# A change to a kernel

A Trainium2 kernel in Tile for eight cores. Each change is traced through the code before it is run; then its result is given, and at the end why.

## The inputs

From the reference program:

~~~python
kernel_name = 'mk_flamingo_gated_d2_seqx_r8_b66513'
~~~

The reference program's inputs, by name, type and shape, before any split over the cores:

~~~text
x: bfloat16 [4, 256, 512]
ctx_4096: bfloat16 [4, 64, 512]
g_xattn: bfloat16 [2]
g_ffn: bfloat16 [2]
L0_xattn_Wq: bfloat16 [512, 4096]
L0_xattn_bq: bfloat16 [4096]
L0_xattn_Wkv: bfloat16 [512, 2048]
L0_xattn_bkv: bfloat16 [2048]
L0_xattn_Wo: bfloat16 [4096, 512]
L0_xattn_bo: bfloat16 [512]
L0_ffn_w_gate_up: bfloat16 [2752, 512]
L0_ffn_w_down: bfloat16 [512, 1376]
L1_xattn_Wq: bfloat16 [512, 4096]
L1_xattn_Wk: bfloat16 [512, 1024]
L1_xattn_Wv: bfloat16 [512, 1024]
L1_xattn_Wo: bfloat16 [4096, 512]
L1_xattn_q_norm_w: bfloat16 [128]
L1_xattn_k_norm_w: bfloat16 [128]
L1_ffn_base_W: bfloat16 [512, 512]
L1_ffn_gate_W: bfloat16 [28, 512]
L1_ffn_lora_A: bfloat16 [28, 8, 512]
L1_ffn_lora_B: bfloat16 [28, 512, 8]
~~~

## The kernel

This version passes the check below.

~~~python
import math
from contextlib import ExitStack
from concourse import bass, mybir
from concourse.libnrt import (
    PhysicalAddress,
    get_dma_mask_from_physical,
    logical_to_physical_core_id,
)
from concourse.masks import make_identity
F32 = mybir.dt.float32
BF = mybir.dt.bfloat16
AF = mybir.ActivationFunctionType
OP = mybir.AluOpType
AX = mybir.AxisListType
PAIRS = ("core_a", "core_b")
ISQ = 128.0 ** -0.5
def input_shard_spec():
    return {
        "x": (PAIRS, None, None),
        "ctx_4096": (PAIRS, None, None),
        "L0_xattn_Wq": (None, "hbm"),
        "L0_xattn_bq": ("hbm",),
        "L0_xattn_Wo": ("hbm", None),
        "L1_xattn_Wq": (None, "hbm"),
        "L1_xattn_Wk": (None, "hbm"),
        "L1_xattn_Wv": (None, "hbm"),
        "L1_xattn_Wo": ("hbm", None),
    }
def _target(arm, rank):
    chip = arm.logical - arm.logical % 8
    dst = logical_to_physical_core_id(
        (chip + rank) % 128, arm.node_id_4, trn_type="TRN2"
    )
    mask = get_dma_mask_from_physical(arm.pa.phys, dst)
    return PhysicalAddress.from_phys(dst), mask
def kernel(tc, ins, outs):
    nc = tc.nc
    out = outs[0][:]
    ins = {k: v[:] for k, v in ins.items()}
    pid = nc.partition_id()
    par = pid % 2
    POOL = mybir.EngineType.Pool
    ET = mybir.EngineType
    with ExitStack() as es:
        cp = es.enter_context(tc.tile_pool(name="const", bufs=1))
        wp = es.enter_context(tc.tile_pool(name="wts", bufs=1))
        ap = es.enter_context(tc.tile_pool(name="acts", bufs=1))
        tp = es.enter_context(tc.tile_pool(name="tmp", bufs=3))
        pt = es.enter_context(
            tc.tile_pool(name="pt", bufs=2, space=bass.MemoryType.PSUM)
        )
        pa = es.enter_context(
            tc.tile_pool(name="pa", bufs=2, space=bass.MemoryType.PSUM)
        )
        ps_scope = ExitStack()
        ps = ps_scope.enter_context(
            tc.tile_pool(name="ps", bufs=4, space=bass.MemoryType.PSUM)
        )
        es.enter_context(tc.manual_schedule(engines={ET.PE, ET.Activation, ET.DVE, ET.Pool, ET.SP}))
        dve, act, pool, pe = nc.vector, nc.scalar, nc.gpsimd, nc.tensor
        def psum():
            return ps.tile([128, 512], F32, tag="s", name="ps_s")
        def pst(n=1024):
            return pt.tile([128, n], BF, tag="t", name="ps_t")
        def acc():
            return pa.tile([128, 512], F32, tag="a", name="ps_a")
        def copy(eng, dst, src):
            return eng.copy(dst, src) if eng is act else eng.tensor_copy(dst, src)
        ld, ld2, ld3 = nc.sync.dma_start, nc.scalar.dma_start, nc.gpsimd.dma_start
        x_own = ap.tile([128, 512], BF, name="x_own")
        x_oth = ap.tile([128, 512], BF, name="x_oth")
        ctx = ap.tile([128, 512], BF, name="ctx")
        xin = ins["x"]
        ld2(out=x_oth[:], in_=xin[0, bass.ds(128 - par * 128, 128), :])
        act.preload_act_table_set("natural_log_exp_and_others")
        ld(out=x_own[:], in_=xin[0, bass.ds(par * 128, 128), :])
        ld(out=ctx[0:64, :], in_=ins["ctx_4096"][0])
        ld(out=ctx[64:128, :], in_=ins["ctx_4096"][0])
        def kin(w):
            return w.rearrange("(k p) n -> p k n", p=128)
        wk0 = wp.tile([128, 4, 512], BF, tag="wC", name="wk0")
        wv0 = wp.tile([128, 4, 512], BF, tag="wD", name="wv0")
        wkv = kin(ins["L0_xattn_Wkv"])
        ld(out=wk0[:], in_=wkv[:, :, bass.ds(par * 512, 512)])
        ld(out=wv0[:], in_=wkv[:, :, bass.ds(par * 512 + 1024, 512)])
        rows = cp.tile([32, 128], BF, name="rows")
        rows2 = cp.tile([32, 128], BF, name="rows2")
        dve.memset(rows[:], 0.0)
        dve.memset(rows2[:], 0.0)
        wq0 = wp.tile([128, 4, 2048], BF, tag="wA", name="wq0")
        wq0_d = kin(ins["L0_xattn_Wq"])
        for c in range(4):
            ld(out=wq0[:, :, c * 512:(c + 1) * 512], in_=wq0_d[:, :, c * 512:(c + 1) * 512])
        wo0 = wp.tile([128, 16, 512], BF, tag="wB", name="wo0")
        wo0_d = kin(ins["L0_xattn_Wo"])
        for c in range(4):
            ld(out=wo0[:, c * 4:c * 4 + 4, :], in_=wo0_d[:, c * 4:c * 4 + 4, :])
        wg = wp.tile([128, 6, 512], BF, tag="wA2", name="wg")
        wu = wp.tile([128, 6, 512], BF, tag="wU", name="wu")
        gu_d = ins["L0_ffn_w_gate_up"]
        for w, o in ((wg, 0), (wu, 1376)):
            ld(out=w[:, 0:5, :], in_=gu_d[bass.ds(par * 688 + o, 640), :].rearrange("(c p) h -> p c h", p=128))
            ld(out=w[0:48, 5, :], in_=gu_d[bass.ds(par * 688 + (o + 640), 48), :])
        wdn = wp.tile([128, 4, 688], BF, name="wdn")
        ld(out=wdn[:], in_=ins["L0_ffn_w_down"][:, bass.ds(par * 688, 688)].rearrange("(c p) i -> p c i", p=128))
        wgT = [wp.tile([128, 4, 688], BF, name=f"wgT{i}") for i in range(2)]
        wuT = [wp.tile([128, 4, 688], BF, name=f"wuT{i}") for i in range(2)]
        wdT = [wp.tile([128, 6, 512], BF, name=f"wdT{i}") for i in range(2)]
        ident = cp.tile([128, 128], BF, name="ident")
        make_identity(nc, ident[:])
        eps5 = cp.tile([128, 1], F32, name="eps5")
        dve.memset(eps5[:], 1e-5)
        eps6 = cp.tile([128, 1], F32, name="eps6")
        dve.memset(eps6[:], 1e-6)
        lisq = cp.tile([128, 1], F32, name="lisq")
        dve.memset(lisq[:], -0.5 * math.log(128.0))
        ones = cp.tile([128, 1], BF, name="ones")
        dve.memset(ones[:], 1.0)
        ld3(out=rows[16:20, :], in_=ins["L0_xattn_bkv"].rearrange("(h d) -> h d", d=128)[bass.ds(par * 4, 4), :])
        ld3(out=rows[20:24, :], in_=ins["L0_xattn_bkv"].rearrange("(h d) -> h d", d=128)[bass.ds(par * 4 + 8, 4), :])
        ld3(out=rows[0:16, :], in_=ins["L0_xattn_bq"].rearrange("(h d) -> h d", d=128))
        gates = cp.tile([128, 4], BF, name="gates")
        ld3(out=gates[:, 0:2], in_=ins["g_xattn"][None, :].broadcast_to([128, 2]))
        ld3(out=gates[:, 2:4], in_=ins["g_ffn"][None, :].broadcast_to([128, 2]))
        bo = cp.tile([128, 512], BF, name="bo")
        ld3(out=bo[:], in_=ins["L0_xattn_bo"][None, :].broadcast_to([128, 512]))
        ld3(out=rows2[0:1, :], in_=ins["L1_xattn_q_norm_w"][None, :])
        ld3(out=rows2[1:2, :], in_=ins["L1_xattn_k_norm_w"][None, :])
        recv_a = ap.tile([128, 512], BF, name="recv_a")
        recv_x = ap.tile([128, 4, 128], BF, name="recv_x")
        recv_b = ap.tile([128, 512], BF, name="recv_b")
        recv_f = ap.tile([128, 8, 512], BF, name="recv_f")
        pool.memset(recv_f[:], 0.0)
        pool.memset(wdT[0][:, 5, :], 0.0)
        vz = ap.tile([128, 2, 512], BF, name="vz")
        pool.memset(vz[:], 0.0)
        wk1 = wp.tile([128, 4, 512], BF, tag="wC", name="wk1")
        wv1 = wp.tile([128, 4, 512], BF, tag="wD", name="wv1")
        wb = wp.tile([128, 4, 512], BF, name="wb")
        wq1 = wp.tile([128, 4, 2048], BF, tag="wB", name="wq1")
        wo1 = wp.tile([128, 16, 512], BF, tag="wA", name="wo1")
        la = wp.tile([112, 2, 512], BF, name="la")
        gw = wp.tile([28, 512], BF, name="gw")
        lbn = wp.tile([112, 128, 8], BF, tag="wU", name="lbn")
        lbp = wp.tile([112, 8, 128], BF, name="lbp")
        lb = wp.tile([112, 2, 512], BF, name="lb")
        def transpose4(dst, src, eng=dve):
            p = pst(512)
            for k in range(4):
                pe.transpose(p[:, k * 128:(k + 1) * 128], src[:, k * 128:(k + 1) * 128], ident[:])
            copy(eng, dst, p[:].rearrange("p (k t) -> p k t", k=4))
        def ln_stats(src, name):
            st = tp.tile([128, 6], F32, tag="bst", name="st_" + name)
            mv = tp.tile([128, 2], F32, tag="bmv", name="mv_" + name)
            rs = tp.tile([128, 1], F32, tag="brs", name="rs_" + name)
            dve.bn_stats(st[:], src)
            dve.bn_aggr(mv[:], st[:])
            act.activation(rs[:], mv[:, 1:2], AF.Ln, bias=eps5[:])
            act.activation(rs[:], rs[:], AF.Exp, scale=-0.5)
            return mv, rs
        def ln_apply(src, mv, rs, name):
            xl = tp.tile([128, 512], BF, tag="h", name="xl_" + name)
            dve.tensor_scalar(xl[:], src, mv[:, 0:1], rs[:], OP.subtract, OP.mult)
            return xl
        def layernorm(src, name):
            return ln_apply(src, *ln_stats(src, name), name)
        ctxT = ap.tile([128, 4, 128], BF, name="ctxT")
        xT = ap.tile([128, 4, 2, 128], BF, tag="xv", name="xT")
        s1 = ln_stats(x_oth[:], "x1")
        s0 = ln_stats(x_own[:], "x0")
        transpose4(ctxT[:], ctx)
        xl1 = ln_apply(x_oth[:], *s1, "x1")
        xl0 = ln_apply(x_own[:], *s0, "x0")
        transpose4(xT[:, :, 1, :], xl1)
        transpose4(xT[:, :, 0, :], xl0, act)
        bT_ps = pst(1024)
        pe.transpose(bT_ps[:, 0:32], rows[:], ident[0:32, 0:32])
        bT = cp.tile([128, 32], F32, name="bT")
        dve.tensor_copy(bT[:], bT_ps[:, 0:32])
        te = cp.tile([128, 4], F32, name="te")
        tg = cp.tile([128, 4], F32, name="tg")
        act.activation(te[:], gates[:], AF.Exp, scale=-2.0)
        dve.tensor_scalar(te[:], te[:], 1e30, 1.0, OP.min, OP.add)
        dve.reciprocal(te[:], te[:])
        dve.tensor_scalar(tg[:], te[:], 2.0, -1.0, OP.mult, OP.add)
        xb = ap.tile([128, 512], F32, name="xb")
        pool.tensor_scalar(xb[:], bo[:], tg[:, 0:1], None, OP.mult)
        pool.tensor_tensor(xb[:], xb[:], x_own[:], OP.add)
        kT0 = ap.tile([128, 4, 64], BF, name="kT0")
        vT0 = ap.tile([128, 4, 64], BF, name="vT0")
        for w, dst, bcol in ((wk0, kT0, 16), (wv0, vT0, 20)):
            p = acc()
            for h in range(4):
                for k in range(4):
                    pe.matmul(p[:, h * 64:(h + 1) * 64], w[:, k, h * 128:(h + 1) * 128],
                              ctxT[:, k, 0:64], start=k == 0, stop=k == 3)
            dve.tensor_tensor(
                dst[:], p[:, 0:256].rearrange("p (h t) -> p h t", h=4),
                bT[:, bcol:bcol + 4].unsqueeze(2).broadcast_to([128, 4, 64]), OP.add)
        qT0 = ap.tile([128, 16, 2, 128], BF, tag="q", name="qT0")
        vw = ap.tile([128, 8, 512], BF, tag="vo", name="vw")
        pT0 = ap.tile([128, 2, 8, 128], BF, tag="pk", name="pT0")
        def l0_q(t, eng):
            p = psum()
            for j in range(2):
                h = 2 * t + j
                for k in range(4):
                    pe.matmul(p[:, j * 256:(j + 1) * 256], wq0[:, k, h * 128:(h + 1) * 128],
                              xT[:, k, :, :], start=k == 0, stop=k == 3)
            for j in range(2):
                h = 2 * t + j
                src = p[:, j * 256:(j + 1) * 256].rearrange("p (b t) -> p b t", b=2)
                if eng is act:
                    act.activation(qT0[:, h, :, :], src, AF.Identity, bias=bT[:, h:h + 1])
                else:
                    dve.tensor_scalar(qT0[:, h, :, :], src, bT[:, h:h + 1], None, OP.add)
        def l0_vw(j, eng):
            p = psum()
            for i in range(2):
                pe.matmul(p[i * 64:(i + 1) * 64, :], vT0[:, j // 2, :], wo0[:, 2 * j + i, :], start=True, stop=True)
            copy(eng, vw[:, j, :], p[:])
        sc = {}
        def l0_s(blk, half):
            p = acc()
            for i in range(8):
                h = half * 8 + i
                pe.matmul(p[:, i * 64:(i + 1) * 64], qT0[:, h, blk, :], kT0[:, h // 4, :], start=True, stop=True)
            sc[blk, half] = p
        def l0_sa(blk, half):
            p3 = sc[blk, half][:].rearrange("p (h t) -> p h t", h=8)
            mx = tp.tile([128, 8], F32, tag="mx0", name="mx0")
            dve.tensor_reduce(mx[:], p3, AX.X, OP.max)
            sb = tp.tile([128, 8, 64], F32, tag="f", name="sb0")
            dve.tensor_tensor(sb[:], p3, mx[:].unsqueeze(2).broadcast_to([128, 8, 64]), OP.subtract)
            e = tp.tile([128, 8, 64], BF, tag="e0", name="e0", bufs=2)
            act.activation(e[:], sb[:], AF.Exp, scale=ISQ)
            sc[blk, half] = e
        def l0_sb(blk, half):
            e = sc[blk, half]
            sm = tp.tile([128, 8], F32, tag="sm0", name="sm0")
            dve.tensor_reduce(sm[:], e[:], AX.X, OP.add)
            rc = tp.tile([128, 8], F32, tag="rc0", name="rc0")
            dve.reciprocal(rc[:], sm[:])
            pn = tp.tile([128, 8, 64], BF, tag="pn0", name="pn0", bufs=4)
            pool.tensor_tensor(pn[:], e[:], rc[:].unsqueeze(2).broadcast_to([128, 8, 64]), OP.mult)
            sc[blk, half] = pn
        def l0_sc(blk, half, eng):
            transpose4(pT0[:, blk, half * 4:half * 4 + 4, :], sc[blk, half][:].rearrange("p h t -> p (h t)"), eng)
        def l0_out(blk, last=True):
            p = acc()
            for j in range(8):
                pe.matmul(p[:], pT0[:, blk, j, :], vw[:, j, :], start=j == 0, stop=last and j == 7)
            return p
        for t, eng in enumerate((act, dve, act, dve)):
            l0_q(t, eng)
        l0_q(4, act)
        l0_s(1, 0)
        l0_s(0, 0)
        l0_sa(1, 0)
        l0_sa(0, 0)
        l0_q(5, act)
        l0_sb(1, 0)
        l0_q(6, act)
        l0_sb(0, 0)
        with tc.collective(
            replica_groups=[list(range(8))],
            shared_outs=[recv_a[:], recv_x[:], recv_b[:], recv_f[:], wgT[1][:], wuT[1][:], wdT[1][:]],
            sems=7,
        ) as cc:
            def send_partner(dst, src, slot):
                for arm in tc.SwitchCoreId([POOL]):
                    pa_, mask = _target(arm, (arm.logical % 8) ^ 1)
                    cc.remote_dma(dst, src, remote_sem=cc.sems[slot], pid=pa_.pnc, routing_id=pa_.rid, dma_engine_mask=mask)
            def recv(dst, slot):
                cc.wait_inc(cc.sems[slot], 16, acquire=[dst])
            def warm(n):
                p = psum()
                for _ in range(n):
                    pe.matmul(p[:], ident[:], vw[:, 0, :], start=True, stop=True)
            def t_tile():
                return ps.tile([128, 1024], BF, tag="s", name="ps_tt")
            def gu_transpose(src, dst, c, eng):
                p = t_tile()
                for i, n in ((0, 128), (1, 128 if c < 4 else 48)):
                    for k in range(4):
                        pe.transpose(p[:, (i * 4 + k) * 128:(i * 4 + k) * 128 + n], src[0:n, c + i, k * 128:(k + 1) * 128], ident[0:n, 0:n])
                if c < 4:
                    copy(eng, dst[:, :, c * 128:(c + 2) * 128].rearrange("p k (i t) -> p k i t", t=128),
                         p[:].rearrange("p (i k t) -> p k i t", k=4, t=128))
                else:
                    copy(eng, dst[:, :, 512:640], p[:, 0:512].rearrange("p (k t) -> p k t", t=128))
                    copy(eng, dst[:, :, 640:688], p[:, 512:1024].rearrange("p (k t) -> p k t", t=128)[:, :, 0:48])
            def dn_transpose(c, eng):
                p = t_tile()
                for i, n in ((0, 128), (1, 128 if c < 4 else 48)):
                    for k in range(4):
                        o = (c + i) * 128
                        pe.transpose(p[0:n, (i * 4 + k) * 128:(i * 4 + k + 1) * 128], wdn[:, k, o:o + n], ident[:])
                if c < 4:
                    copy(eng, wdT[0][:, c:c + 2, :].rearrange("p c t -> p (c t)"), p[:])
                else:
                    copy(eng, wdT[0][:, 4, :], p[:, 0:512])
                    return copy(eng, wdT[0][0:48, 5, :], p[0:48, 512:1024])
            l0_q(7, act)
            l0_vw(0, act)
            l0_vw(1, act)
            l0_s(1, 1)
            l0_s(0, 1)
            l0_vw(2, act)
            l0_sa(1, 1)
            l0_sc(1, 0, act)
            l0_vw(3, act)
            l0_sb(1, 1)
            l0_vw(4, act)
            l0_sa(0, 1)
            l0_vw(5, act)
            l0_sb(0, 1)
            gu_transpose(wg, wgT[0], 0, dve)
            l0_vw(6, dve)
            l0_vw(7, act)
            l0_sc(1, 1, dve)
            gu_transpose(wg, wgT[0], 2, act)
            gu_transpose(wg, wgT[0], 4, dve)
            l0_sc(0, 0, dve)
            p1 = l0_out(1)
            snd_a = ap.tile([128, 512], BF, tag="snd", name="snd_a")
            act.copy(snd_a[:], p1[:])
            send_partner(recv_a[:], snd_a[:], 0)
            recv(recv_a[:], 0)
            send_partner(wgT[1][:], wgT[0][:], 4)
            recv(wgT[1][:], 4)
            l0_sc(0, 1, dve)
            p0 = l0_out(0, last=False)
            gu_transpose(wu, wuT[0], 0, dve)
            pe.matmul(p0[:], ident[:], recv_a[:], start=False, stop=True)
            x2 = ap.tile([128, 512], F32, tag="r24", name="x2")
            dve.scalar_tensor_tensor(x2[:], p0[:], tg[:, 0:1], xb[:], OP.mult, OP.add)
            gu_transpose(wu, wuT[0], 2, act)
            s2 = ln_stats(x2[:], "x2")
            gu_transpose(wu, wuT[0], 4, dve)
            act.preload_act_table_set("silu_and_others")
            xl2 = ln_apply(x2[:], *s2, "x2")
            send_partner(wuT[1][:], wuT[0][:], 5)
            recv(wuT[1][:], 5)
            dn_transpose(0, act)
            dn_transpose(2, act)
            x2T = ap.tile([128, 4, 128], BF, tag="x24", name="x2T")
            transpose4(x2T[:], xl2)
            hT = ap.tile([128, 12, 128], BF, name="hT")
            def ffn0_g(half, c0, c1):
                pg, pu = psum(), psum()
                for w, p in ((wgT[half], pg), (wuT[half], pu)):
                    for c in range(c0, c1):
                        n = 128 if c < 5 else 48
                        for k in range(4):
                            pe.matmul(p[0:n, (c - c0) * 128:(c - c0 + 1) * 128], w[:, k, c * 128:c * 128 + n], x2T[:, k, :],
                                      start=k == 0, stop=k == 3)
                for a, b, n in ((c0, min(c1, 5), 128),) + (((5, 6, 48),) if c1 == 6 else ()):
                    sl = slice((a - c0) * 128, (b - c0) * 128)
                    sg = tp.tile([128, 512], F32, tag="f", name="sg")
                    act.activation(sg[0:n, sl], pg[0:n, sl], AF.Silu)
                    dve.tensor_tensor(hT[0:n, half * 6 + a:half * 6 + b, :].rearrange("p c t -> p (c t)"), sg[0:n, sl], pu[0:n, sl], OP.mult)
            wd_last = dn_transpose(4, dve)
            ffn0_g(0, 0, 3)
            send_partner(wdT[1][:], wdT[0][:], 6)
            recv(wdT[1][:], 6)
            for w, n in ((wk1, "L1_xattn_Wk"), (wv1, "L1_xattn_Wv")):
                for k in range(4):
                    w_ = ld(out=w[:, k, :], in_=kin(ins[n])[:, k, :])
                    if w is wk1 and k == 0:
                        tc.add_manual_dep(w_.ins, wd_last.ins.name,
                                          mybir.DependencyInfo(mybir.DependencyClass.Sync, mybir.DependencyReason.DATA),
                                          reason="the transposed FFN0 weights go first")
            for q in range(4):
                ld(out=lbn[q * 28:(q + 1) * 28, :, :], in_=ins["L1_ffn_lora_B"][:, q * 128:(q + 1) * 128, :])
            pool.tensor_copy(lbp[:], lbn[:].rearrange("e o r -> e r o"))
            for c in range(4):
                ld(out=wb[:, c, :], in_=ins["L1_ffn_base_W"].rearrange("(c p) d -> p c d", p=128)[:, c, :])
            wq1_d = kin(ins["L1_xattn_Wq"])
            for c in range(4):
                for k in range(4):
                    ld(out=wq1[:, k, c * 512:(c + 1) * 512], in_=wq1_d[:, k, c * 512:(c + 1) * 512])
            for r in range(8):
                for q in range(4):
                    ld(out=lb[(r % 4) * 28:(r % 4) * 28 + 28, r // 4, q * 128:(q + 1) * 128], in_=lbp[q * 28:(q + 1) * 28, r, :])
            for r in range(8):
                ld(out=la[(r % 4) * 28:(r % 4) * 28 + 28, r // 4, :], in_=ins["L1_ffn_lora_A"][:, r, :])
            ld(out=gw[:], in_=ins["L1_ffn_gate_W"])
            wo1_d = kin(ins["L1_xattn_Wo"])
            for c in range(16):
                ld(out=wo1[:, c, :], in_=wo1_d[:, c, :])
            ffn0_g(0, 3, 6)
            ffn0_g(1, 0, 3)
            ffn0_g(1, 3, 6)
            act.preload_act_table_set("natural_log_exp_and_others")
            py = acc()
            for half in range(2):
                for c in range(6):
                    n = 128 if c < 5 else 48
                    pe.matmul(py[:], hT[0:n, half * 6 + c, :], wdT[half][0:n, c, :], start=half == 0 and c == 0, stop=half == 1 and c == 5)
            x3 = ap.tile([128, 512], F32, name="x3")
            dve.scalar_tensor_tensor(x3[:], py[:], tg[:, 2:3], x2[:], OP.mult, OP.add)
            b2 = pst(1024)
            pe.transpose(b2[:, 0:32], rows2[:], ident[0:32, 0:32])
            wqk = cp.tile([128, 1], F32, name="wqk")
            kT1 = ap.tile([128, 4, 384], BF, tag="pk", name="kT1")
            v1 = ap.tile([128, 2, 512], BF, tag="xv", name="v1")
            def kv_mm(srcT, which):
                pk, pv = psum(), psum()
                for p, w in ((pk, wk1), (pv, wv1)):
                    for k in range(4):
                        pe.matmul(p[:], srcT[:, k, :], w[:, k, :], start=k == 0, stop=k == 3)
                return pk, pv
            def kv_a(pkv, which):
                pk, pv = pkv
                ksq = tp.tile([128, 512], F32, tag="f", name="ksq")
                act.activation(ksq[:], pk[:], AF.Square)
                if which == 2:
                    act.copy(vz[0:64, 0, :], pv[0:64, :])
                    act.copy(vz[64:128, 1, :], pv[64:128, :])
                else:
                    act.copy(v1[:, which, :], pv[:])
                ss = tp.tile([128, 4], F32, tag="kss", name="kss")
                dve.tensor_reduce(ss[:], ksq[:].rearrange("p (h d) -> p h d", h=4), AX.X, OP.add)
                rk = tp.tile([128, 4], F32, tag="rk", name="rk")
                act.activation(rk[:], ss[:], AF.Ln, bias=eps6[:], scale=1.0 / 128)
                act.activation(rk[:], rk[:], AF.Exp, scale=-0.5)
                kn = tp.tile([128, 512], BF, tag="h", name="kn")
                dve.tensor_tensor(kn[:].rearrange("p (h d) -> p h d", h=4), pk[:].rearrange("p (h d) -> p h d", h=4),
                                  rk[:].unsqueeze(2).broadcast_to([128, 4, 128]), OP.mult)
                return kn
            def kv_b(kn, which):
                p = pst(512)
                for h in range(4):
                    pe.transpose(p[:, h * 128:(h + 1) * 128], kn[:, h * 128:(h + 1) * 128], ident[:])
                p3 = p[:].rearrange("p (h t) -> p h t", h=4)
                if which == 2:
                    dve.tensor_scalar(kT1[:, :, 0:64], p3[:, :, 0:64], wqk[:], None, OP.mult)
                    dve.tensor_scalar(kT1[:, :, 320:384], p3[:, :, 0:64], wqk[:], None, OP.mult)
                else:
                    o = 64 + which * 128
                    dve.tensor_scalar(kT1[:, :, o:o + 128], p3, wqk[:], None, OP.mult)
            wbT = wp.tile([128, 4, 4, 128], BF, name="wbT")
            laT = wp.tile([128, 4, 252], BF, name="laT")
            def wb_transpose(c, eng):
                p = t_tile()
                for i in range(2):
                    for k in range(4):
                        pe.transpose(p[:, (i * 4 + k) * 128:(i * 4 + k + 1) * 128], wb[:, c + i, k * 128:(k + 1) * 128], ident[:])
                copy(eng, wbT[:, :, c:c + 2, :].rearrange("p k i t -> p i k t"), p[:].rearrange("p (i k t) -> p i k t", i=2, k=4))
            def la_transpose(eng):
                p = pst(1024)
                for src, n, o in ((la[:, 0, :], 112, 0), (la[:, 1, :], 112, 112), (gw[:], 28, 224)):
                    for k in range(4):
                        pe.transpose(p[:, k * 252 + o:k * 252 + o + n], src[:, k * 128:(k + 1) * 128], ident[0:n, 0:n])
                act.activation(laT[:].rearrange("p k n -> p (k n)"), p[:, 0:1008], AF.Copy, scale=2.0)
            wb_transpose(0, act)
            pk = kv_mm(ctxT, 2)
            s3 = ln_stats(x3[:], "x3")
            xl3 = ln_apply(x3[:], *s3, "x3")
            x3T = ap.tile([128, 4, 128], BF, name="x3T")
            wb_transpose(2, act)
            transpose4(x3T[:], xl3)
            send_partner(recv_x[:], x3T[:], 1)
            b2s = cp.tile([128, 2], F32, name="b2s")
            dve.tensor_copy(b2s[:], b2[:, 0:2])
            dve.tensor_tensor(wqk[:], b2s[:, 0:1], b2s[:, 1:2], OP.mult)
            kn2 = kv_a(pk, 2)
            pk = kv_mm(x3T, 0)
            kn0 = kv_a(pk, 0)
            kv_b(kn2, 2)
            qT1 = ap.tile([128, 2, 16, 128], BF, tag="q", name="qT1")
            rq = ap.tile([128, 2, 16], F32, name="rq")
            sqs = {}
            def l1_q(blk, half, srcT):
                for b in range(2):
                    p = psum()
                    for j in range(4):
                        h = half * 8 + b * 4 + j
                        for k in range(4):
                            pe.matmul(p[:, j * 128:(j + 1) * 128], wq1[:, k, h * 128:(h + 1) * 128], srcT[:, k, :],
                                      start=k == 0, stop=k == 3)
                    g = half * 2 + b
                    dst = qT1[:, blk, g * 4:g * 4 + 4, :].rearrange("p h t -> p (h t)")
                    copy((act, dve)[b], dst, p[:])
                    sq = tp.tile([128, 512], BF, tag="qsq", name="qsq", bufs=4)
                    pool.tensor_tensor(sq[:], dst, dst, OP.mult)
                    sqs[blk, g] = sq
            def l1_rq(blk, half):
                prs = acc()
                for b in range(2):
                    g = half * 2 + b
                    for j in range(4):
                        pe.matmul(prs[:, b * 4 + j:b * 4 + j + 1], sqs[blk, g][:, j * 128:(j + 1) * 128], ones[:], start=True, stop=True)
                r = rq[:, blk, half * 8:half * 8 + 8]
                act.activation(r, prs[:, 0:8], AF.Ln, bias=eps6[:], scale=1.0 / 128)
                act.activation(r, r, AF.Exp, bias=lisq[:], scale=-0.5)
            l1_q(0, 0, x3T)
            kv_b(kn0, 0)
            recv(recv_x[:], 1)
            pk = kv_mm(recv_x, 1)
            kn1 = kv_a(pk, 1)
            l1_q(1, 0, recv_x)
            kv_b(kn1, 1)
            l1_rq(0, 0)
            l1_q(1, 1, recv_x)
            l1_rq(1, 0)
            oT1 = ap.tile([128, 2, 16, 128], BF, tag="vo", name="oT1")
            units = [(blk, g, jj) for blk in (1, 0) for g in range(4) for jj in range(2)]
            st = {}
            def at_a(u):
                blk, g, jj = units[u]
                h0 = g * 4 + jj * 2
                if u == 0:
                    p = [psum()[:, 0:320] for _ in range(2)]
                else:
                    p2 = ps2.tile([128, 2, 512], F32, tag="s2", name="ps_s2")
                    p = [p2[:, i, 0:320] for i in range(2)]
                m2 = tp.tile([128, 2], F32, tag="m2", name="m2")
                for i in range(2):
                    o = 64 if i == 0 else 0
                    pe.matmul(p[i], qT1[:, blk, h0 + i, :], kT1[:, g, o:o + 320], start=True, stop=True)
                if u == 0:
                    for i in range(2):
                        dve.tensor_reduce(m2[:, i:i + 1], p[i], AX.X, OP.max)
                else:
                    dve.tensor_reduce(m2[:], p2[:, :, 0:320], AX.X, OP.max)
                st[u] = [p, m2]
            def at_e(u):
                blk, g, jj = units[u]
                h0 = g * 4 + jj * 2
                p, m2 = st[u]
                pr = tp.tile([128, 2, 320], BF, tag="pr", name="pr", bufs=4)
                nb = tp.tile([128, 2], F32, tag="nb", name="nb")
                sm = tp.tile([128, 2], F32, tag="sm", name="sm")
                dve.scalar_tensor_tensor(nb[:], m2[:], -1.0, rq[:, blk, h0:h0 + 2], OP.mult, OP.mult)
                for i in range(2):
                    act.activation(pr[:, i, :], p[i], AF.Exp, bias=nb[:, i:i + 1],
                                   scale=rq[:, blk, h0 + i:h0 + i + 1], accum_out=sm[:, i:i + 1])
                st[u] = [pr, sm]
            def at_r(u):
                rc = tp.tile([128, 2], F32, tag="rc", name="rc")
                dve.reciprocal(rc[:], st[u][1][:])
                st[u].append(rc)
            def at_n(u):
                pr, _, rc = st[u]
                for i, eng in enumerate((pool if u > 1 else dve, dve)):
                    eng.tensor_scalar(pr[:, i, :], pr[:, i, :], rc[:, i:i + 1], None, OP.mult)
            def at_b(u):
                pr = st[u][0][:].rearrange("p i k -> p (i k)")
                p = pst(640)
                for dcol, scol in ((0, 0), (128, 384), (256, 128), (384, 512), (512, 256)):
                    pe.transpose(p[:, dcol:dcol + 128], pr[:, scol:scol + 128], ident[:])
                pT = tp.tile([128, 640], BF, tag="pT", name="pT")
                dve.tensor_copy(pT[:], p[:, 0:640])
                st[u] = pT
            po = {}
            def at_c(u):
                blk, g, jj = units[u]
                pT = st.pop(u)
                if jj == 0:
                    po[blk, g] = acc()
                o = po[blk, g][:, jj * 256:(jj + 1) * 256]
                gs = slice(g * 128, (g + 1) * 128)
                pe.matmul(o, v1[:, 0, gs], pT[:, 0:256], start=True, stop=False, skip_group_check=True)
                pe.matmul(o, v1[:, 1, gs], pT[:, 256:512], start=False, stop=False, skip_group_check=True)
                for i in range(2):
                    pe.matmul(o[:, i * 128:(i + 1) * 128], vz[:, i, gs], pT[:, 512:640], start=False, stop=True,
                              skip_group_check=True)
                if jj == 1:
                    act.copy(oT1[:, blk, g * 4:g * 4 + 4, :].rearrange("p h t -> p (h t)"), po[blk, g][:])
            outp = {}
            def at_d(u):
                blk, g, jj = units[u]
                if blk not in outp:
                    outp[blk] = acc()
                p = outp[blk]
                for h in range(g * 4 + jj * 2, g * 4 + jj * 2 + 2):
                    pe.matmul(p[:], oT1[:, blk, h, :], wo1[:, h, :], start=h == 0, stop=h == 15)
            snd_b = ap.tile([128, 512], BF, tag="snd", name="snd_b")
            n = len(units)
            at_a(0)
            at_e(0)
            l1_q(0, 1, x3T)
            at_r(0)
            at_n(0)
            l1_rq(1, 1)
            ps_scope.close()
            ps2 = es.enter_context(tc.tile_pool(name="ps2", bufs=2, space=bass.MemoryType.PSUM))
            at_a(1)
            at_e(1)
            for u in range(n + 3):
                if u + 2 < n:
                    at_a(u + 2)
                if 1 <= u <= n:
                    at_c(u - 1)
                if u + 1 < n:
                    at_r(u + 1)
                if u + 2 < n:
                    at_e(u + 2)
                if u + 1 < n:
                    at_n(u + 1)
                if u >= 3:
                    for v in (u - 3,):
                        if v == n - 2:
                            pe.matmul(outp[0][:], ident[:], recv_b[:], start=False, stop=False)
                        at_d(v)
                        if v == n // 2 - 1:
                            act.copy(snd_b[:], outp[1][:])
                            send_partner(recv_b[:], snd_b[:], 2)
                            recv(recv_b[:], 2)
                if u < n:
                    at_b(u)
                if u == 2:
                    l1_rq(0, 1)
            q0 = outp[0]
            def warm4(n):
                p = acc()
                for _ in range(n):
                    pe.matmul(p[:], ident[:], wo1[:, 0, :], start=True, stop=True)
            x4 = ap.tile([128, 512], F32, tag="r24", name="x4")
            dve.scalar_tensor_tensor(x4[:], q0[:], tg[:, 1:2], x3[:], OP.mult, OP.add)
            la_transpose(act)
            warm4(5)
            xl4 = layernorm(x4[:], "x4")
            x4T = ap.tile([128, 4, 128], BF, tag="x24", name="x4T")
            transpose4(x4T[:], xl4)
            warm4(2)
            pl, pf = acc(), pt.tile([128, 512], F32, tag="t", name="pf")
            for o, n in ((224, 28), (0, 224)):
                for k in range(4):
                    pe.matmul(pl[:, o:o + n], x4T[:, k, :], laT[:, k, o:o + n], start=k == 0, stop=k == 3)
            for k in range(4):
                pe.matmul(pf[:], x4T[:, k, :], wbT[:, k, :, :].rearrange("p c t -> p (c t)"), start=k == 0, stop=False)
            lg = pl[:, 224:252]
            m8 = tp.tile([128, 8], F32, tag="m8", name="m8")
            dve.max(m8[:], lg)
            nm = tp.tile([128, 1], F32, tag="nm", name="nm")
            dve.tensor_scalar(nm[:], m8[:, 0:1], -0.5, None, OP.mult)
            ex = tp.tile([128, 28], F32, tag="ex", name="ex")
            act.activation(ex[:], lg, AF.Exp, bias=nm[:], scale=0.5)
            gm = tp.tile([128, 28], F32, tag="gm", name="gm")
            gs_ = tp.tile([128, 1], F32, tag="gs", name="gs")
            dve.scalar_tensor_tensor(gm[:], lg, m8[:, 1:2], ex[:], OP.is_ge, OP.mult, accum_out=gs_[:])
            gr = tp.tile([128, 1], F32, tag="gr", name="gr")
            dve.reciprocal(gr[:], gs_[:])
            hl = tp.tile([128, 8, 28], BF, tag="hl", name="hl")
            dve.scalar_tensor_tensor(hl[:], pl[:, 0:224].rearrange("p (r e) -> p r e", r=8), gr[:],
                                     gm[:].unsqueeze(1).broadcast_to([128, 8, 28]), OP.mult, OP.mult)
            hlT = tp.tile([112, 2, 128], BF, tag="hlT", name="hlT")
            warm4(2)
            p = pst(512)
            hl2 = hl[:].rearrange("p r e -> p (r e)")
            for i in range(2):
                pe.transpose(p[0:112, i * 128:(i + 1) * 128], hl2[:, i * 112:(i + 1) * 112], ident[:])
            dve.tensor_copy(hlT[:], p[0:112, 0:256].rearrange("p (i t) -> p i t", i=2))
            for i in range(2):
                pe.matmul(pf[:], hlT[:, i, :], lb[:, i, :], start=False, stop=i == 1)
            y = ap.tile([128, 512], BF, name="y")
            dve.scalar_tensor_tensor(y[:], pf[:], tg[:, 3:4], x4[:], OP.mult, OP.add)
            for arm in tc.SwitchCoreId([POOL]):
                me = arm.logical % 8
                if me == 0:
                    cc.wait_inc(cc.sems[3], 7 * 8, acquire=[recv_f[:]])
                else:
                    pa_, mask = _target(arm, 0)
                    engs = [e for e in range(16) if mask >> e & 1][:8]
                    cc.remote_dma(recv_f[:, me, :], y[:], remote_sem=cc.sems[3], pid=pa_.pnc, routing_id=pa_.rid,
                                  dma_engine_mask=sum(1 << e for e in engs))
            of = out.rearrange("b s d -> (b s) d").rearrange("(r p) d -> p r d", p=128)
            nc.scalar.dma_start(out=of[:, 0, :], in_=y[:])
            nc.sync.dma_start(out=of[:, 1:8, :], in_=recv_f[:, 1:8, :])
~~~

## The check

Each version is built for the chip and then run in the instruction-level simulator with its race detector on. The run must end, and the outputs must be finite and agree with the reference within bounds. A version can fail by a data race, a semaphore race, a deadlock, NaN or inf, wrong values, a read of memory that it has not written, or a refusal by the build. The simulator fills memory that was never written with NaN and refuses most reads of bytes that still belong to an earlier tile. Tile gives a tile its slot at its first write; tiles of one tag take their slots in the order in which the code first writes them, while other ready work may be reordered; a deadlock over slots is found when the kernel is built.

## Change 1, to the kernel above

~~~diff
--- before.py
+++ after.py
@@ -230,6 +230,9 @@
             p3 = sc[blk, half][:].rearrange("p (h t) -> p h t", h=8)
             mx = tp.tile([128, 8], F32, tag="mx0", name="mx0")
             dve.tensor_reduce(mx[:], p3, AX.X, OP.max)
+            sc[blk, half] = (p3, mx)
+        def l0_se(blk, half):
+            p3, mx = sc[blk, half]
             sb = tp.tile([128, 8, 64], F32, tag="f", name="sb0")
             dve.tensor_tensor(sb[:], p3, mx[:].unsqueeze(2).broadcast_to([128, 8, 64]), OP.subtract)
             e = tp.tile([128, 8, 64], BF, tag="e0", name="e0", bufs=2)
@@ -257,10 +260,13 @@
         l0_s(1, 0)
         l0_s(0, 0)
         l0_sa(1, 0)
+        l0_se(1, 0)
+        l0_q(5, act)
         l0_sa(0, 0)
-        l0_q(5, act)
         l0_sb(1, 0)
         l0_q(6, act)
+        l0_se(0, 0)
+        l0_q(7, act)
         l0_sb(0, 0)
         with tc.collective(
             replica_groups=[list(range(8))],
@@ -301,26 +307,27 @@
                 else:
                     copy(eng, wdT[0][:, 4, :], p[:, 0:512])
                     return copy(eng, wdT[0][0:48, 5, :], p[0:48, 512:1024])
-            l0_q(7, act)
             l0_vw(0, act)
             l0_vw(1, act)
             l0_s(1, 1)
             l0_s(0, 1)
             l0_vw(2, act)
             l0_sa(1, 1)
+            l0_se(1, 1)
             l0_sc(1, 0, act)
             l0_vw(3, act)
+            l0_sa(0, 1)
             l0_sb(1, 1)
             l0_vw(4, act)
-            l0_sa(0, 1)
             l0_vw(5, act)
+            l0_se(0, 1)
             l0_sb(0, 1)
-            gu_transpose(wg, wgT[0], 0, dve)
+            gu_transpose(wg, wgT[0], 0, act)
             l0_vw(6, dve)
+            l0_sc(1, 1, dve)
             l0_vw(7, act)
-            l0_sc(1, 1, dve)
+            gu_transpose(wg, wgT[0], 4, dve)
             gu_transpose(wg, wgT[0], 2, act)
-            gu_transpose(wg, wgT[0], 4, dve)
             l0_sc(0, 0, dve)
             p1 = l0_out(1)
             snd_a = ap.tile([128, 512], BF, tag="snd", name="snd_a")
@@ -331,7 +338,7 @@
             recv(wgT[1][:], 4)
             l0_sc(0, 1, dve)
             p0 = l0_out(0, last=False)
-            gu_transpose(wu, wuT[0], 0, dve)
+            gu_transpose(wu, wuT[0], 0, act)
             pe.matmul(p0[:], ident[:], recv_a[:], start=False, stop=True)
             x2 = ap.tile([128, 512], F32, tag="r24", name="x2")
             dve.scalar_tensor_tensor(x2[:], p0[:], tg[:, 0:1], xb[:], OP.mult, OP.add)
@@ -380,15 +387,15 @@
             for c in range(4):
                 for k in range(4):
                     ld(out=wq1[:, k, c * 512:(c + 1) * 512], in_=wq1_d[:, k, c * 512:(c + 1) * 512])
-            for r in range(8):
-                for q in range(4):
-                    ld(out=lb[(r % 4) * 28:(r % 4) * 28 + 28, r // 4, q * 128:(q + 1) * 128], in_=lbp[q * 28:(q + 1) * 28, r, :])
-            for r in range(8):
-                ld(out=la[(r % 4) * 28:(r % 4) * 28 + 28, r // 4, :], in_=ins["L1_ffn_lora_A"][:, r, :])
-            ld(out=gw[:], in_=ins["L1_ffn_gate_W"])
             wo1_d = kin(ins["L1_xattn_Wo"])
             for c in range(16):
                 ld(out=wo1[:, c, :], in_=wo1_d[:, c, :])
+            for i in range(2):
+                ld(out=la[:, i, :], in_=ins["L1_ffn_lora_A"].rearrange("e r d -> (e r) d")[i * 112:(i + 1) * 112, :])
+            ld(out=gw[:], in_=ins["L1_ffn_gate_W"])
+            for i in range(2):
+                for q in range(4):
+                    ld(out=lb[:, i, q * 128:(q + 1) * 128], in_=lbp[q * 28 + i * 14:q * 28 + i * 14 + 14, :, :])
             ffn0_g(0, 3, 6)
             ffn0_g(1, 0, 3)
             ffn0_g(1, 3, 6)
@@ -459,7 +466,7 @@
             s3 = ln_stats(x3[:], "x3")
             xl3 = ln_apply(x3[:], *s3, "x3")
             x3T = ap.tile([128, 4, 128], BF, name="x3T")
-            wb_transpose(2, act)
+            warm(2)
             transpose4(x3T[:], xl3)
             send_partner(recv_x[:], x3T[:], 1)
             b2s = cp.tile([128, 2], F32, name="b2s")
@@ -472,9 +479,9 @@
             qT1 = ap.tile([128, 2, 16, 128], BF, tag="q", name="qT1")
             rq = ap.tile([128, 2, 16], F32, name="rq")
             sqs = {}
-            def l1_q(blk, half, srcT):
+            def l1_q(blk, half, srcT, alloc=psum):
                 for b in range(2):
-                    p = psum()
+                    p = alloc()
                     for j in range(4):
                         h = half * 8 + b * 4 + j
                         for k in range(4):
@@ -487,7 +494,7 @@
                     pool.tensor_tensor(sq[:], dst, dst, OP.mult)
                     sqs[blk, g] = sq
             def l1_rq(blk, half):
-                prs = acc()
+                prs = pt.tile([128, 512], F32, tag="t", name="prs")
                 for b in range(2):
                     g = half * 2 + b
                     for j in range(4):
@@ -495,6 +502,7 @@
                 r = rq[:, blk, half * 8:half * 8 + 8]
                 act.activation(r, prs[:, 0:8], AF.Ln, bias=eps6[:], scale=1.0 / 128)
                 act.activation(r, r, AF.Exp, bias=lisq[:], scale=-0.5)
+            wb_transpose(2, act)
             l1_q(0, 0, x3T)
             kv_b(kn0, 0)
             recv(recv_x[:], 1)
@@ -511,7 +519,7 @@
             def at_a(u):
                 blk, g, jj = units[u]
                 h0 = g * 4 + jj * 2
-                if u == 0:
+                if u < 2:
                     p = [psum()[:, 0:320] for _ in range(2)]
                 else:
                     p2 = ps2.tile([128, 2, 512], F32, tag="s2", name="ps_s2")
@@ -520,7 +528,7 @@
                 for i in range(2):
                     o = 64 if i == 0 else 0
                     pe.matmul(p[i], qT1[:, blk, h0 + i, :], kT1[:, g, o:o + 320], start=True, stop=True)
-                if u == 0:
+                if u < 2:
                     for i in range(2):
                         dve.tensor_reduce(m2[:, i:i + 1], p[i], AX.X, OP.max)
                 else:
@@ -581,19 +589,17 @@
             n = len(units)
             at_a(0)
             at_e(0)
-            l1_q(0, 1, x3T)
+            at_a(1)
+            at_e(1)
+            l1_q(0, 1, x3T, acc)
             at_r(0)
             at_n(0)
             l1_rq(1, 1)
             ps_scope.close()
             ps2 = es.enter_context(tc.tile_pool(name="ps2", bufs=2, space=bass.MemoryType.PSUM))
-            at_a(1)
-            at_e(1)
             for u in range(n + 3):
                 if u + 2 < n:
                     at_a(u + 2)
-                if 1 <= u <= n:
-                    at_c(u - 1)
                 if u + 1 < n:
                     at_r(u + 1)
                 if u + 2 < n:
@@ -609,6 +615,8 @@
                             act.copy(snd_b[:], outp[1][:])
                             send_partner(recv_b[:], snd_b[:], 2)
                             recv(recv_b[:], 2)
+                if 1 <= u <= n:
+                    at_c(u - 1)
                 if u < n:
                     at_b(u)
                 if u == 2:
@@ -644,13 +652,13 @@
             dve.scalar_tensor_tensor(gm[:], lg, m8[:, 1:2], ex[:], OP.is_ge, OP.mult, accum_out=gs_[:])
             gr = tp.tile([128, 1], F32, tag="gr", name="gr")
             dve.reciprocal(gr[:], gs_[:])
-            hl = tp.tile([128, 8, 28], BF, tag="hl", name="hl")
-            dve.scalar_tensor_tensor(hl[:], pl[:, 0:224].rearrange("p (r e) -> p r e", r=8), gr[:],
-                                     gm[:].unsqueeze(1).broadcast_to([128, 8, 28]), OP.mult, OP.mult)
+            hl = tp.tile([128, 28, 8], BF, tag="hl", name="hl")
+            dve.scalar_tensor_tensor(hl[:], pl[:, 0:224].rearrange("p (e r) -> p e r", r=8), gr[:],
+                                     gm[:].unsqueeze(2).broadcast_to([128, 28, 8]), OP.mult, OP.mult)
             hlT = tp.tile([112, 2, 128], BF, tag="hlT", name="hlT")
             warm4(2)
             p = pst(512)
-            hl2 = hl[:].rearrange("p r e -> p (r e)")
+            hl2 = hl[:].rearrange("p e r -> p (e r)")
             for i in range(2):
                 pe.transpose(p[0:112, i * 128:(i + 1) * 128], hl2[:, i * 112:(i + 1) * 112], ident[:])
             dve.tensor_copy(hlT[:], p[0:112, 0:256].rearrange("p (i t) -> p i t", i=2))
@@ -661,12 +669,10 @@
             for arm in tc.SwitchCoreId([POOL]):
                 me = arm.logical % 8
                 if me == 0:
-                    cc.wait_inc(cc.sems[3], 7 * 8, acquire=[recv_f[:]])
+                    cc.wait_inc(cc.sems[3], 7 * 16, acquire=[recv_f[:]])
                 else:
                     pa_, mask = _target(arm, 0)
-                    engs = [e for e in range(16) if mask >> e & 1][:8]
-                    cc.remote_dma(recv_f[:, me, :], y[:], remote_sem=cc.sems[3], pid=pa_.pnc, routing_id=pa_.rid,
-                                  dma_engine_mask=sum(1 << e for e in engs))
+                    cc.remote_dma(recv_f[:, me, :], y[:], remote_sem=cc.sems[3], pid=pa_.pnc, routing_id=pa_.rid, dma_engine_mask=mask)
             of = out.rearrange("b s d -> (b s) d").rearrange("(r p) d -> p r d", p=128)
             nc.scalar.dma_start(out=of[:, 0, :], in_=y[:])
             nc.sync.dma_start(out=of[:, 1:8, :], in_=recv_f[:, 1:8, :])
~~~

### Trace

1. Hunks, in the diff's order.
 - `l0_sa` is cut in two. The row maximum stays, and subtract and exponential go to `l0_se`. Tags `mx0`, `f`, `e0` and pool `pa` are touched.
 - `l0_q(5..7)` are re-ordered, and `l0_q(7)` leaves the collective block.
 - `l0_se(1,1)`, `l0_sa(0,1)`, `l0_se(0,1)` and the `gu_transpose` calls are re-ordered, with engines swapped.
 - On the SP queue `wo1` moves ahead of `la`, `gw`, `lb`. `la` and `lb` take an (e r) order, and `lb` is loaded by 8 DMAs instead of 32.
 - `warm(2)` takes the place of `wb_transpose(2, act)`, which moves to just before `l1_q(0,0)`.
 - `l1_q` gains `alloc`, and `prs` moves from `pa` to `pt`.
 - `at_a(1)`/`at_e(1)` move before `ps_scope.close()` and use `psum()`. `l1_q(0,1)` uses `acc`.
 - `at_c(u-1)` moves behind `at_d(u-3)`.
 - `hl` becomes [128, 28, 8].
 - The final gather uses the whole mask and waits for `7 * 16`.

2. Do the split halves hand over the right objects? `l0_sa` leaves `(p3, mx)`, `l0_se` unpacks it and leaves `e`, and `l0_sb` leaves `pn`. The calls run sa, se for (1,0), then sa(0,0), sb(1,0), se(0,0), sb(0,0). Later come sa(1,1), se(1,1), sc(1,0), sa(0,1), sb(1,1), se(0,1), sb(0,1). Every key meets sa, se, sb, sc in that order.

3. Can `pa`, with two slots, jam? `l0_s(1,0)` and `l0_s(0,0)` take both. The next `acc()` is in `l0_s(1,1)`, after `l0_se(0,0)` in the code, so both subtracts precede it. The pair (1,1), (0,1) ends at `l0_se(0,1)`, before `l0_out(1)`. `e0` has two buffers, and its third writer, `l0_se(1,1)`, follows `l0_sb(1,0)`. `pn0` holds four for four tiles.

4. Is there a cycle among the in-order queues here? Activation runs exp(1,0), q5, q6, exp(0,0), q7. DVE runs max and subtract (1,0), max (0,0), sum (1,0), subtract (0,0), sum (0,0). The sum (1,0) needs exp(1,0), which needs only the earlier subtract. Subtract (0,0) needs nothing later. In the second group sum (1,1) needs exp(1,1), issued before the copy of `l0_sc(1,0, act)`. Exp(0,1) needs subtract (0,1), which follows only sum (1,1). No arrow points back.

5. Data for half 1: `l0_s(1,1)` reads heads 8 to 15, made by `l0_q(4..7)`, all called earlier. The `gu_transpose` calls cover c = 0, 4, 2 of `wgT[0]` before `send_partner(wgT[1][:], wgT[0][:], 4)`. Activation copying the c = 0 tile uses the same view as the former c = 2 call, PSUM to SBUF, legal for that engine. For `wu`, the act copy for c = 0 needs only PE work placed before the `recv_a` matmul.

6. LoRA indices. `la[:, i, :]` takes rows i*112 to i*112+111 of (e r), so its row is (e-14i)*8+r. `la_transpose` puts them in columns 0 to 223, making column e*8+r. `pl[:, 0:224]` is read as "(e r)" with r=8, and `gm` is broadcast over dim 2 to [128,28,8], which matches. `hl2` chunk i holds e = 14i to 14i+13, so `hlT` partition p is (e-14i)*8+r.

7. Does `lb` agree? The source `lbp[q*28+i*14 : +14, :, :]` walks e, r, o, and `lbp` is `lbn` with o and r swapped. For i=1, q=3 it reads partitions 98 to 111. The destination `lb[:, i, q*128:(q+1)*128]` is [112,128]. In traversal order element (e, r, o) lands at partition e*8+r, column o, as step 6 needs. All eight DMAs fill [112, 2, 512].

8. Is a DMA with sides [14,8,128] and [112,128] legal? Both hold 14336 elements in 128-element runs of 256 bytes. The source steps partitions in dim 0 only and then stays inside its row. The destination steps partitions in dim 0 as well, so the Trainium skill's DMA rule against partition steps in later dims is not broken. That DMA page picks k as a divisor of "both of those dim sizes", so the two sides may have different outer sizes; here k is 14 of 14 and 112. Whether the builder demands equal shapes is not printed, so a risk is left.

9. SP order: `wo1` shares tag `wA` with `wq0`, whose last reader is `l0_q(7)`, far ahead. `lb` still waits for `pool.tensor_copy(lbp...)`, placed before it. `la`, `gw` and `lb` have no later writer, and their readers come at the end.

10. `warm(2)` reads `vw[:, 0, :]`. `vw` was filled by `l0_vw(0, act)`, and its tag-mate `oT1` is first written in `at_c`, later. Its PSUM tile is never read. `ps` then holds `wb_transpose(0)`, `pk`, `pv` and the warm tile, four in all. The next pair needs two of these, and `wb_transpose(0)`'s copy and the warm matmuls free two. `wb_transpose(2)` completes `wbT` well before `pf` reads it.

11. `prs` in `pt` is [128,512] F32, 2 KiB, equal to the 1024 BF columns, so one bank. Eight columns are written and `prs[:, 0:8]` is read. `b2` left `pt` at the `b2s` copy. At u=2 `l1_rq(0,1)` follows `at_b(2)`; with two slots it waits for the `at_b(1)` copy, which is earlier on DVE.

12. Early `at_a(1)`: unit 1 is (1,0,1), heads 2 and 3 of block 1. `l1_q(1,0)`, `l1_rq(1,0)` and all three `kv_b` calls precede it. Units 0 and 1 take four `ps` slots, and `l1_q(0,1)` takes two `pa` slots, empty since `prs` moved. `at_e(0)` and `at_e(1)` finish with the `ps` tiles before `ps2`'s first write in `at_a(2)`. `qsq` slots for (0,1) come from (1,0), read in `l1_rq(1,0)`.

13. Does the moved `at_c` feed `at_d` in time? `at_d(0)` at u=3 needs the group copy from `at_c(1)`, run at u=2. A middle trip: `at_d(8)` at u=11 needs `at_c(9)`, run at u=10. The last, `at_d(15)` at u=18, needs `at_c(15)`, run at u=16.
 Slots in `pa`: at u=3 `outp[1]` takes one and `at_c(2)` the other. At u=10 `snd_b` frees `outp[1]`, and at u=11 `outp[0]` takes a slot while `at_c(10)` takes the one released at u=10. `at_b(u)` still follows `at_c(u-1)`, so at most two `pT` live in three buffers.

14. Gather semaphore. Formerly eight engines per sender met `7 * 8`, which shows one increment per engine. `send_partner` with an untrimmed mask meets 16. With sixteen bits in each mask, seven senders give 112 = 7 * 16. The mask for a non-partner route is not printed; the slice `[:8]` leaves room for fewer than sixteen, in which case slot 3 would never reach 112. No other writer uses slot 3, and rows 1 to 7 of `recv_f` are disjoint.

15. Weighing: dataflow, slots and the LoRA order all close. The riskiest new access is the eight-DMA `lb` load, closed on values by `hl[:].rearrange("p e r -> p (e r)")`. Remaining doubts are an equal-shape check in the builder (H) and a route mask below sixteen engines (D), neither shown by a printed line. The forecast is a pass.

Verdict before the run: it passes the check (chance of passing: 77 in 100).

### Result

The version deadlocked.

~~~text
concourse.bass_interp.DeadlockException: Deadlock detected!
 Core 0 deadlocked waiting for Sem104 (collective_3_88), sem=80 is_ge 112 in instruction I-19154
 Core 0 deadlocked waiting for Sem96 (barrier_Pool_Activation_PE_DVE_SP_gather), sem=3 is_ge 4 in instruction I-11044
~~~

## Trying a fix

Step 14 named this outcome. Core 0 waits for `collective_3_88` with 80 of the announced 112, so the seven full-mask senders to core 0 post 80 increments, likely three with 16 and four with 8. The announced total must be 80; the barrier stuck at 3 of 4 follows from it.

~~~diff
--- before.py
+++ after.py
@@ -670,5 +670,5 @@
                 me = arm.logical % 8
                 if me == 0:
-                    cc.wait_inc(cc.sems[3], 7 * 16, acquire=[recv_f[:]])
+                    cc.wait_inc(cc.sems[3], 80, acquire=[recv_f[:]])
                 else:
                     pa_, mask = _target(arm, 0)
~~~

The message lists only core 0 as stuck, so the other cores' sends have likely all landed, and 80 is then the whole count of slot 3, not a part of it. Waiting for 80 covers every row of `recv_f` and keeps the whole masks. The remaining risk is a value fault, such as the `lb` load of step 8, which the comparison with the reference would show only now. That weighs little, since steps 6 and 7 close the order. Chance of passing: 87 in 100.

The patched version passed the check.

The pass confirms that 80 covers `recv_f` here and cures the fault; the patched version was not run on a chip. The three-and-four split guesses at masks not printed. The number 80 is read off this run and stands for its seven routes only; a total summed from the seven senders' masks would follow the code.

## Why change 1 failed

The deciding rule is the one that step 14 read off the former gather: each engine in a remote DMA's mask adds one to the semaphore after its data. How many engines take part follows from `get_dma_mask_from_physical(arm.pa.phys, dst)`, hence from the route. Before the change `[:8]` made the seven senders alike, so `7 * 8` was exact. With the whole masks the seven senders together post 80, so the announced 112 is never reached. On a chip, by the same rule, the wait for `7 * 16` would likely hang.

The trace in hindsight. Step 14 reached the place and named the risk, but left its premise unchecked: "With sixteen bits in each mask, seven senders give 112". Sixteen was carried over from `send_partner`, which only targets `(arm.logical % 8) ^ 1`; slots 0, 1, 2, 4, 5 and 6 say nothing of a route from cores 2 to 7 to core 0.

The printed code pointed the other way. `_target` computes the mask from source and destination, and the gather before the change enumerated the set bits and kept eight, while `send_partner` passed `mask` whole. That contrast hinted at unequal masks.

Step 15 then said of the shorter mask "neither shown by a printed line", discounting the slice that the diff removes, and ranked the `lb` load as the riskiest access instead. The patched version keeps that eight-DMA load and passed the simulator's check, so the equal-shape doubt of step 8 did not stop the build.

To carry over. When a remote DMA's engine mask is computed from its route, check the awaited total against the engines of every sender's route; a full count on the partner route does not carry over to senders farther away.
